# A change to a kernel

A Trainium2 kernel in Tile. Each change is traced through the code before it is run; then its result is given, and at the end why.

## The kernel

This version passes the check below.

~~~python
from contextlib import ExitStack
import concourse.bass as bass
import concourse.tile as tile
from concourse import mybir
from concourse.masks import make_identity
from concourse._compat import with_exitstack
F32 = mybir.dt.float32
I32 = mybir.dt.int32
AF = mybir.ActivationFunctionType
ALU = mybir.AluOpType
AX = mybir.AxisListType
P = 128
GROUPS = 32
EPS = 1e-5
HEADS0, D0 = 4, 64
HEADS1, D1 = 8, 32
TB = 512
DEN_MAX = 1e25
DEN_MIN = 1e-20
class Later:
    def __init__(self):
        self.queue = []
    def after(self, steps, fn):
        self.queue.append([steps, fn])
    def tick(self):
        due = []
        for q in self.queue:
            q[0] -= 1
        due = [q for q in self.queue if q[0] <= 0]
        self.queue = [q for q in self.queue if q[0] > 0]
        for _, fn in due:
            fn()
    def flush(self):
        while self.queue:
            self.tick()
@with_exitstack
def kernel_body(
    ctx: ExitStack,
    tc: tile.TileContext,
    x: bass.AP,
    w_proj: bass.AP,
    b_proj: bass.AP,
    w_out: bass.AP,
    b_out: bass.AP,
    gn1_w: bass.AP,
    gn1_b: bass.AP,
    gn2_w: bass.AP,
    gn2_b: bass.AP,
    qkv_wT: bass.AP,
    proj_wT: bass.AP,
    proj_b: bass.AP,
    phys_bias: bass.AP,
    mlp_w1T: bass.AP,
    mlp_b1: bass.AP,
    mlp_w2T: bass.AP,
    mlp_b2: bass.AP,
    out: bass.AP,
):
    nc = tc.nc
    B, C, S = x.shape
    HID = mlp_w1T.shape[1]
    CC = C // P
    SB = S // P
    NT = S // TB
    HC = HID // P
    GSZ = C // GROUPS
    const = ctx.enter_context(tc.tile_pool(name="const", bufs=1))
    wp = const.tile([P, CC, 3, HEADS0, D0], F32, name="wp")
    for t in (1, 0, 2):
        for cc in range(CC):
            nc.scalar.dma_start(
                wp[:, cc, t],
                w_proj[cc * P : (cc + 1) * P, :].rearrange(
                    "p (h t d) -> p t h d", t=3, d=D0
                )[:, t],
            )
    bp = b_proj.rearrange("(g i t d) -> i t d g", i=2, t=3, d=D0)
    bqk = const.tile([P, 2, HEADS0 // 2], F32, name="bqk")
    for i in range(2):
        for t in range(2):
            nc.gpsimd.dma_start(bqk[i * D0 : (i + 1) * D0, t, :], bp[i, t])
    bv = const.tile([P, HEADS0, D0], F32, name="bv")
    nc.gpsimd.dma_start(
        bv,
        b_proj.rearrange("(h t d) -> t h d", t=3, d=D0)[2].partition_broadcast(P),
    )
    pb = const.tile([P, HEADS1], F32, name="pb")
    nc.gpsimd.dma_start(pb, phys_bias.partition_broadcast(P))
    def load_vec(v, n, name):
        t = const.tile([P, n], F32, name=name)
        nc.gpsimd.dma_start(t, v.rearrange("(c p) -> p c", p=P))
        return t
    bo = load_vec(b_out, CC, "bo")
    g1w = load_vec(gn1_w, CC, "g1w")
    g1b = load_vec(gn1_b, CC, "g1b")
    g2w = load_vec(gn2_w, CC, "g2w")
    g2b = load_vec(gn2_b, CC, "g2b")
    pjb = load_vec(proj_b, CC, "pjb")
    m1b = load_vec(mlp_b1, HC, "m1b")
    m2b = load_vec(mlp_b2, CC, "m2b")
    def load_mat(w, name):
        k, n = w.shape
        t = const.tile([P, k // P, n], F32, name=name)
        nc.scalar.dma_start(t, w.rearrange("(c p) n -> p c n", p=P))
        return t
    wo = load_mat(w_out, "wo")
    wq = load_mat(qkv_wT, "wq")
    wpj = load_mat(proj_wT, "wpj")
    w1 = load_mat(mlp_w1T, "w1")
    w2 = load_mat(mlp_w2T, "w2")
    ident = const.tile([P, P], F32, name="ident")
    make_identity(nc, ident)
    gind = const.tile([P, P // GSZ], F32, name="gind")
    nc.vector.tensor_reduce(
        gind, ident.rearrange("p (g j) -> p g j", j=GSZ), AX.X, ALU.add
    )
    gavg = const.tile([P, P // GSZ, GSZ], F32, name="gavg")
    nc.vector.tensor_scalar(
        gavg,
        gind.unsqueeze(2).to_broadcast([P, P // GSZ, GSZ]),
        1.0 / GSZ,
        None,
        ALU.mult,
    )
    gavg = gavg.rearrange("p g j -> p (g j)")
    mhalf = const.tile([P, CC], F32, name="mhalf")
    nc.gpsimd.memset(mhalf, -0.5)
    ones = const.tile([P, D0], F32, name="ones")
    nc.gpsimd.memset(ones, 1.0)
    ebias = const.tile([P, HEADS1], F32, name="ebias")
    nc.scalar.activation(ebias, pb, AF.Exp)
    eones = const.tile([P, HEADS1, D1], F32, name="eones")
    nc.vector.tensor_copy(eones, ebias.unsqueeze(2).to_broadcast([P, HEADS1, D1]))
    in_range = const.tile([P, 1], I32, name="in_range")
    with ExitStack() as first:
        first_pass(
            first, tc, x, out,
            dict(
                wp=wp, bqk=bqk, bv=bv, pb=pb, bo=bo, g1w=g1w, g1b=g1b, g2w=g2w,
                g2b=g2b, pjb=pjb, m1b=m1b, m2b=m2b, wo=wo, wq=wq, wpj=wpj, w1=w1,
                w2=w2, ident=ident, gavg=gavg, mhalf=mhalf, ones=ones, eones=eones,
                in_range=in_range,
            ),
        )
    good = nc.values_load(in_range[0:1, 0:1], min_val=0, max_val=1)
    with tc.If(good == 0):
        with ExitStack() as again:
            general_pass(
                again, tc, x, out,
                dict(
                    wp=wp, bqk=bqk, bv=bv, pb=pb, bo=bo, g1w=g1w, g1b=g1b, g2w=g2w,
                    g2b=g2b, pjb=pjb, m1b=m1b, m2b=m2b, wo=wo, wq=wq, wpj=wpj, w1=w1,
                    w2=w2, ident=ident, gavg=gavg, mhalf=mhalf,
                ),
            )
def first_pass(ctx, tc, x, out, k):
    nc = tc.nc
    B, C, S = x.shape
    CC, SB, NT = C // P, S // P, S // TB
    HC = k["w1"].shape[2] // P
    later = Later()
    act = ctx.enter_context(tc.tile_pool(name="act", bufs=1))
    work = ctx.enter_context(tc.tile_pool(name="work", bufs=2))
    small = ctx.enter_context(tc.tile_pool(name="small", bufs=2))
    ps_s = ctx.enter_context(
        tc.tile_pool(name="ps_s", bufs=3, space=bass.MemoryType.PSUM)
    )
    ps_a = ctx.enter_context(
        tc.tile_pool(name="ps_a", bufs=2, space=bass.MemoryType.PSUM)
    )
    def wide(name):
        return ps_s.tile([P, 2, TB], F32, tag="s", name=name)
    def bank(name):
        return ps_a.tile([P, TB], F32, tag="acc", name=name)
    blocks = 2 * B * NT * CC
    dsum = act.tile([P, blocks], F32, name="dsum")
    lsum = act.tile([P, blocks], F32, name="lsum")
    block = iter(range(blocks))
    def load_x(b):
        t = act.tile([P, CC, S], F32, tag="x", name=f"x_{b}", bufs=3)
        for cc in range(CC):
            nc.sync.dma_start(t[:, cc, :], x[b, cc * P : (cc + 1) * P, :])
        return t
    cols = [P]
    def product(o, w, r, **flags):
        for c0 in range(0, P, cols[0]):
            sl = slice(c0, c0 + cols[0])
            nc.tensor.matmul(o[sl], w[:, sl], r, **flags)
    def attention(layer, b, D, qT, kT, v_of, ones_of, scale, project):
        key = f"{layer}_{b}"
        G = P // D
        items = [(t, c) for t in range(NT) for c in range(CC)]
        units = [(i, kb) for i in range(len(items)) for kb in range(SB)]
        per = 6 // G
        steps = [units[n : n + per] for n in range(0, len(units), per)]
        res = act.tile([P, CC, S], F32, tag="res", name=f"res_{key}")
        accs, held, sums = {}, {}, {}
        def scores(i, kb):
            t, c = items[i]
            tiles = [wide(f"s_{key}_{i}_{kb}_{n}") for n in range(G // 2)]
            for g in range(G):
                nc.tensor.matmul(
                    tiles[g // 2][:, g % 2, :],
                    kT[g * D : (g + 1) * D, c, kb * P : (kb + 1) * P],
                    qT[g * D : (g + 1) * D, c, t * TB : (t + 1) * TB],
                    start=True,
                    stop=True,
                )
            es = []
            for n, s in enumerate(tiles):
                e = work.tile(
                    [P, 2, TB], F32, tag="e", name=f"e_{key}_{i}_{kb}_{n}", bufs=8
                )
                nc.scalar.activation(e, s, AF.Exp, scale=scale)
                es.append(e)
            return i, kb, es
        def weigh(i, kb, es):
            t, c = items[i]
            if kb == 0:
                accs[i] = bank(f"acc_{key}_{i}")
            for g in range(G):
                nc.tensor.matmul(
                    accs[i][g * D : (g + 1) * D, :],
                    v_of(c * G + g, kb),
                    es[g // 2][:, g % 2, :],
                    start=(kb == 0),
                    stop=(kb == SB - 1),
                )
            if kb == 0:
                held[i] = es
                return
            if kb == 1:
                sums[i] = [
                    work.tile([P, 2, TB], F32, tag="es", name=f"es_{key}_{i}_{n}", bufs=4)
                    for n in range(G // 2)
                ]
            for n, e in enumerate(es):
                d = sums[i][n]
                nc.vector.tensor_add(d, held[i][n] if kb == 1 else d, e)
            if kb == SB - 1:
                r = res[:, c, t * TB : (t + 1) * TB]
                nc.scalar.copy(r, accs.pop(i))
                later.after(2, lambda: normalise(i, r))
        def normalise(i, r):
            t, c = items[i]
            den = bank(f"den_{key}_{i}")
            for g in range(G):
                nc.tensor.matmul(
                    den[g * D : (g + 1) * D, :],
                    ones_of(c * G + g),
                    sums[i][g // 2][:, g % 2, :],
                    start=True,
                    stop=True,
                )
            at = next(block)
            d = work.tile([P, TB], F32, tag="d", name=f"d_{key}_{i}", bufs=1)
            nc.scalar.activation(
                d, den, AF.Identity, accum_out=dsum[:, at : at + 1]
            )
            nc.scalar.activation(
                den, den, AF.Exp, scale=-1.0 / DEN_MIN, accum_out=lsum[:, at : at + 1]
            )
            nc.vector.reciprocal(d, d)
            nc.vector.tensor_mul(r, r, d)
            if c == CC - 1:
                later.after(3, lambda: project(t, res))
        cols[0] = D
        pending = []
        for step in steps:
            now = [scores(*u) for u in step]
            for p in pending:
                weigh(*p)
            pending = now
            yield
        for p in pending:
            weigh(*p)
        yield
        cols[0] = P
    def out_proj(key, w, nk, src, bias, xs, t, stats):
        ps = wide(f"{key}_{t}")
        for co in range(CC):
            for kc in range(nk):
                product(
                    ps[:, co, :],
                    w[:, kc, co * P : (co + 1) * P],
                    src(kc),
                    start=(kc == 0),
                    stop=(kc == nk - 1),
                )
        for co in range(CC):
            y = xs[:, co, t * TB : (t + 1) * TB]
            nc.vector.scalar_tensor_tensor(
                y, ps[:, co, :], bias[:, co : co + 1], y, ALU.add, ALU.add
            )
            if stats is not None:
                nc.vector.bn_stats(stats[:, co, t, :], y)
    def group_norm(key, src, stats, gw, gb, y):
        st = {}
        def means():
            mv = small.tile([P, CC, 2], F32, tag="mv", name=f"mv_{key}")
            for cc in range(CC):
                nc.vector.bn_aggr(mv[:, cc, :], stats[:, cc].rearrange("p t k -> p (t k)"))
            mean_c = small.tile([P, CC], F32, tag="mean_c", name=f"mean_c_{key}")
            nc.vector.tensor_copy(mean_c, mv[:, :, 0])
            st.update(mv=mv, mean_c=mean_c)
            later.after(1, variances)
        def variances():
            ps = bank(f"gm_{key}")
            product(ps[:, :CC], k["gavg"], st["mean_c"], start=True, stop=True)
            mean = small.tile([P, CC], F32, tag="mean", name=f"mean_{key}")
            nc.vector.tensor_copy(mean, ps[:, :CC])
            dv = small.tile([P, CC], F32, tag="dv", name=f"dv_{key}")
            nc.vector.tensor_sub(dv, st["mean_c"], mean)
            nc.vector.tensor_mul(dv, dv, dv)
            tv = small.tile([P, CC], F32, tag="tv", name=f"tv_{key}")
            nc.vector.tensor_add(tv, dv, st["mv"][:, :, 1])
            st.update(mean=mean, tv=tv)
            later.after(1, apply)
        def apply():
            ps = bank(f"gv_{key}")
            product(ps[:, :CC], k["gavg"], st["tv"], start=True, stop=True)
            rstd = small.tile([P, CC], F32, tag="rstd", name=f"rstd_{key}")
            nc.vector.tensor_scalar(rstd, ps[:, :CC], EPS, None, ALU.add)
            nc.gpsimd.tensor_tensor(rstd, rstd, k["mhalf"], ALU.pow)
            a = small.tile([P, CC], F32, tag="ga", name=f"ga_{key}")
            nc.vector.tensor_mul(a, rstd, gw)
            ma = small.tile([P, CC], F32, tag="gma", name=f"gma_{key}")
            nc.vector.tensor_mul(ma, st["mean"], a)
            c = small.tile([P, CC], F32, tag="gc", name=f"gc_{key}")
            nc.vector.tensor_sub(c, gb, ma)
            for t in range(NT):
                sl = slice(t * TB, (t + 1) * TB)
                for cc in range(CC):
                    nc.vector.tensor_scalar(
                        y[:, cc, sl], src[:, cc, sl],
                        a[:, cc : cc + 1], c[:, cc : cc + 1], ALU.mult, ALU.add,
                    )
        means()
    def qkv(key, D, src, weights, b_qk, b_v, v_op, qT, kT, v_dst):
        def qk(ch, which, dst):
            ps = wide(f"qk_{key}_{ch}_{which}")
            for t in range(NT):
                for cc in range(CC):
                    product(
                        ps[:, t, :],
                        weights(cc, which)[:, ch * P : (ch + 1) * P],
                        src[:, cc, t * TB : (t + 1) * TB],
                        start=(cc == 0),
                        stop=(cc == CC - 1),
                    )
            d = dst[:, ch, :].rearrange("p (t s) -> p t s", t=NT)
            if b_qk is None:
                nc.scalar.copy(d, ps)
            else:
                nc.scalar.activation(
                    d, ps, AF.Identity, bias=b_qk[:, which, ch : ch + 1]
                )
        def v(half):
            ps = wide(f"v_{key}_{half}")
            n = SB // 2
            for i in range(n):
                sb = half * n + i
                o = ps[:, i // 2, (i % 2) * C : (i % 2 + 1) * C]
                for cc in range(CC):
                    product(
                        o,
                        src[:, cc, sb * P : (sb + 1) * P],
                        weights(cc, 2),
                        start=(cc == 0),
                        stop=(cc == CC - 1),
                    )
            H = C // D
            nc.vector.tensor_tensor(
                v_dst[:, half * n : (half + 1) * n],
                ps.rearrange("p a (b h d) -> p (a b) h d", b=2, d=D),
                b_v.unsqueeze(1).to_broadcast([P, n, H, D]),
                v_op,
            )
        pieces = []
        for ch in range(CC):
            pieces.append(lambda ch=ch: qk(ch, 1, kT))
            pieces.append(lambda ch=ch: qk(ch, 0, qT))
        return pieces + [lambda: v(0), lambda: v(1)]
    def qkv_0(b, xb):
        q = act.tile([P, CC, S], F32, tag="q0", name=f"q0_{b}")
        kk = act.tile([P, CC, S], F32, tag="k0", name=f"k0_{b}")
        v = act.tile([P, SB, HEADS0, D0], F32, tag="v0", name=f"v0_{b}")
        return (q, kk, v), qkv(
            f"a{b}", D0, xb,
            lambda cc, which: k["wp"][:, cc, which].rearrange("p h d -> p (h d)"),
            k["bqk"], k["bv"], ALU.add, q, kk, v,
        )
    def qkv_1(b, xn):
        q = act.tile([P, CC, S], F32, tag="q1", name=f"q1_{b}")
        kk = act.tile([P, CC, S], F32, tag="k1", name=f"k1_{b}")
        v = act.tile([P, SB, HEADS1, D1], F32, tag="v1", name=f"v1_{b}")
        return (q, kk, v), qkv(
            f"b{b}", D1, xn,
            lambda cc, which: k["wq"][:, cc, which * C : (which + 1) * C],
            None, k["eones"], ALU.mult, q, kk, v,
        )
    def attention_0(b, qkv_tiles, xb, norm):
        q, kk, v = qkv_tiles
        stats = small.tile([P, CC, NT, 6], F32, tag="st0", name=f"st0_{b}", bufs=2)
        def project(t, res):
            out_proj(
                f"o{b}", k["wo"], CC,
                lambda kc: res[:, kc, t * TB : (t + 1) * TB],
                k["bo"], xb, t, stats,
            )
            if t == NT - 1:
                norm(stats)
        return attention(
            "a", b, D0, q, kk, lambda h, kb: v[:, kb, h], lambda h: k["ones"],
            float(D0) ** -0.5, project,
        )
    def attention_1(b, qkv_tiles, xb, norm):
        q, kk, v = qkv_tiles
        stats = small.tile([P, CC, NT, 6], F32, tag="st1", name=f"st1_{b}", bufs=2)
        def project(t, res):
            out_proj(
                f"j{b}", k["wpj"], CC,
                lambda kc: res[:, kc, t * TB : (t + 1) * TB],
                k["pjb"], xb, t, stats,
            )
            if t == NT - 1:
                norm(stats)
        return attention(
            "b", b, D1, q, kk, lambda h, kb: v[:, kb, h], lambda h: k["eones"][:, h],
            float(D1) ** -0.5, project,
        )
    def mlp(b, xb, hn):
        gs = {}
        def hidden(t, hp):
            ps = wide(f"m1_{b}_{t}_{hp}")
            for n in range(2):
                hc = 2 * hp + n
                for cc in range(CC):
                    nc.tensor.matmul(
                        ps[:, n, :],
                        k["w1"][:, cc, hc * P : (hc + 1) * P],
                        hn[:, cc, t * TB : (t + 1) * TB],
                        start=(cc == 0),
                        stop=(cc == CC - 1),
                    )
                g = work.tile([P, TB], F32, tag="g", name=f"g_{b}_{t}_{hc}", bufs=16)
                nc.scalar.activation(
                    g, ps[:, n, :], AF.Gelu, bias=k["m1b"][:, hc : hc + 1]
                )
                gs[t, hc] = g
        def reduce(t, co, half):
            n = TB // 2
            ps = wide(f"m2_{b}_{t}_{co}_{half}")[:, 0, :n]
            for hc in range(HC):
                product(
                    ps,
                    k["w2"][:, hc, co * P : (co + 1) * P],
                    gs[t, hc][:, half * n : (half + 1) * n],
                    start=(hc == 0),
                    stop=(hc == HC - 1),
                )
            y = xb[:, co, t * TB + half * n : t * TB + (half + 1) * n]
            nc.vector.scalar_tensor_tensor(
                y, ps, k["m2b"][:, co : co + 1], y, ALU.add, ALU.add
            )
            if half:
                nc.sync.dma_start(
                    out[b, co * P : (co + 1) * P, t * TB : (t + 1) * TB],
                    xb[:, co, t * TB : (t + 1) * TB],
                )
        return (
            [lambda t=t, hp=hp: hidden(t, hp) for t in range(NT) for hp in range(HC // 2)],
            [
                lambda t=t, co=co, half=half: reduce(t, co, half)
                for t in range(NT) for co in range(CC) for half in range(2)
            ],
        )
    def run(stage, fill=None):
        for n, _ in enumerate(stage):
            later.tick()
            if fill and n in fill:
                fill[n]()
    def run_pieces(pieces):
        for piece in pieces:
            piece()
            later.tick()
    xs = {0: load_x(0)}
    tiles0, first_qkv = qkv_0(0, xs[0])
    run_pieces(first_qkv)
    hidden, outputs = [], []
    for b in range(B):
        if b + 1 < B:
            xs[b + 1] = load_x(b + 1)
        xn = act.tile([P, CC, S], F32, tag="res", name=f"xn_{b}")
        run(
            attention_0(
                b, tiles0, xs[b],
                lambda st, b=b, xn=xn: group_norm(
                    f"g{b}", xs[b], st, k["g1w"], k["g1b"], xn
                ),
            )
        )
        first_qkv = []
        if b + 1 < B:
            tiles0, first_qkv = qkv_0(b + 1, xs[b + 1])
        run_pieces(first_qkv if b == 0 else hidden)
        later.flush()
        fill = outputs + (first_qkv if b > 0 else [])
        last = NT * CC * SB - 1
        tiles1, second_qkv = qkv_1(b, xn)
        run_pieces(second_qkv)
        hn = act.tile([P, CC, S], F32, tag="gn", name=f"hn_{b}")
        run(
            attention_1(
                b, tiles1, xs[b],
                lambda st, b=b, hn=hn: group_norm(
                    f"h{b}", xs[b], st, k["g2w"], k["g2b"], hn
                ),
            ),
            {n * last // max(len(fill) - 1, 1): piece for n, piece in enumerate(fill)},
        )
        hidden, outputs = mlp(b, xs[b], hn)
    later.flush()
    run_pieces(hidden + outputs)
    ok = small.tile([P, 2], F32, name="ok", bufs=1)
    for j, (what, most) in enumerate(((dsum, DEN_MAX), (lsum, 1e-6))):
        top = small.tile([P, 1], F32, tag="top", name=f"top_{j}")
        nc.vector.tensor_reduce(top, what, AX.X, ALU.add)
        nc.vector.tensor_scalar(ok[:, j : j + 1], top, most, None, ALU.is_le)
    both = small.tile([P, 1], F32, name="both", bufs=1)
    nc.vector.tensor_mul(both, ok[:, 0:1], ok[:, 1:2])
    row = bank("ok_row")
    nc.tensor.transpose(row[0:1, :P], both, k["ident"])
    least = small.tile([P, 1], F32, name="least", bufs=1)
    nc.vector.tensor_reduce(least[0:1], row[0:1, :P], AX.X, ALU.min)
    nc.vector.tensor_copy(k["in_range"][0:1], least[0:1])
def general_pass(ctx, tc, x, out, k):
    nc = tc.nc
    B, C, S = x.shape
    CC, SB, NT, QT = C // P, S // P, S // TB, TB // P
    HC = k["w1"].shape[2] // P
    act = ctx.enter_context(tc.tile_pool(name="g_act", bufs=1))
    work = ctx.enter_context(tc.tile_pool(name="g_work", bufs=2))
    small = ctx.enter_context(tc.tile_pool(name="g_small", bufs=2))
    ps_s = ctx.enter_context(
        tc.tile_pool(name="g_ps_s", bufs=2, space=bass.MemoryType.PSUM)
    )
    ps_m = ctx.enter_context(
        tc.tile_pool(name="g_ps_m", bufs=4, space=bass.MemoryType.PSUM)
    )
    pbs = small.tile([P, HEADS1], F32, name="pbs", bufs=1)
    nc.vector.tensor_scalar(pbs, k["pb"], float(D1) ** 0.5, None, ALU.mult)
    def mm_tile(name):
        return ps_m.tile([P, TB], F32, tag="mm", name=name)
    def attention(key, H, D, qA, kA, vA, scale, bias, resT):
        nb = H // qA.shape[1]
        per = P // D
        for t in range(NT):
            tb = slice(t * TB, (t + 1) * TB)
            for h in range(H):
                lo, sl = (h % nb) * 64, h // nb
                nm = small.tile([P, QT], F32, tag="nm", name=f"nm_{key}_{t}_{h}")
                for j in range(QT):
                    qb = t * QT + j
                    s = ps_s.tile([P, NT, TB], F32, tag="s", name=f"m_{key}_{t}_{h}_{j}")
                    for u in range(NT):
                        nc.tensor.matmul(
                            s[:, u, :],
                            qA[lo : lo + D, sl, qb * P : (qb + 1) * P],
                            kA[lo : lo + D, sl, u * TB : (u + 1) * TB],
                            start=True,
                            stop=True,
                        )
                    nc.vector.tensor_reduce(
                        nm[:, j : j + 1], s, AX.XY, ALU.max, negate=True
                    )
                row = mm_tile(f"row_{key}_{t}_{h}")
                for j in range(QT):
                    nc.tensor.transpose(
                        row[0:1, j * P : (j + 1) * P], nm[:, j : j + 1], k["ident"]
                    )
                d = qA[lo + D : lo + D + 1, sl, tb]
                if bias is None:
                    nc.vector.tensor_copy(d, row[0:1, :])
                else:
                    nc.vector.tensor_scalar(
                        d, row[0:1, :], pbs[0:1, h : h + 1], None, ALU.subtract
                    )
                acc = mm_tile(f"acc_{key}_{t}_{h}")
                for kb in range(SB):
                    s = ps_s.tile([P, NT, TB], F32, tag="s", name=f"w_{key}_{t}_{h}_{kb}")
                    nc.tensor.matmul(
                        s[:, 0, :],
                        kA[lo : lo + D + 1, sl, kb * P : (kb + 1) * P],
                        qA[lo : lo + D + 1, sl, tb],
                        start=True,
                        stop=True,
                    )
                    e = work.tile([P, TB], F32, tag="e", name=f"e_{key}_{t}_{h}_{kb}")
                    nc.scalar.activation(
                        e, s[:, 0, :], AF.Exp, scale=scale,
                        bias=0.0 if bias is None else bias[:, h : h + 1],
                    )
                    nc.tensor.matmul(
                        acc[: 2 * D, :],
                        vA[:, kb, h].rearrange("p o d -> p (o d)"),
                        e,
                        start=(kb == 0),
                        stop=(kb == SB - 1),
                    )
                rden = work.tile([P, TB], F32, tag="rden", name=f"rden_{key}_{t}_{h}")
                nc.vector.reciprocal(rden[:D, :], acc[D : 2 * D, :])
                r0 = (h % per) * D
                nc.vector.tensor_mul(
                    resT[r0 : r0 + D, h // per, tb], acc[:D, :], rden[:D, :]
                )
    def out_proj(key, w, nk, src, bias, xs, t, stats):
        for co in range(CC):
            ps = mm_tile(f"{key}_{t}_{co}")
            for kc in range(nk):
                nc.tensor.matmul(
                    ps,
                    w[:, kc, co * P : (co + 1) * P],
                    src(kc),
                    start=(kc == 0),
                    stop=(kc == nk - 1),
                )
            y = xs[:, co, t * TB : (t + 1) * TB]
            nc.vector.scalar_tensor_tensor(
                y, ps, bias[:, co : co + 1], y, ALU.add, ALU.add
            )
            if stats is not None:
                nc.vector.bn_stats(stats[:, co, t, :], y)
    def group_norm(key, src, stats, gw, gb):
        def tiny(name):
            return small.tile([P, CC], F32, tag=name, name=f"{name}_{key}")
        mv = small.tile([P, CC, 2], F32, tag="mv", name=f"mv_{key}")
        for cc in range(CC):
            nc.vector.bn_aggr(mv[:, cc, :], stats[:, cc].rearrange("p t k -> p (t k)"))
        mean_c, mean, dv, sq, tv = (tiny(n) for n in ("mean_c", "mean", "dv", "sq", "tv"))
        ve, rstd, a, ma, c = (tiny(n) for n in ("ve", "rstd", "a", "ma", "c"))
        nc.vector.tensor_copy(mean_c, mv[:, :, 0])
        ps = mm_tile(f"gm_{key}")
        nc.tensor.matmul(ps[:, :CC], k["gavg"], mean_c, start=True, stop=True)
        nc.vector.tensor_copy(mean, ps[:, :CC])
        nc.vector.tensor_sub(dv, mean_c, mean)
        nc.vector.tensor_mul(sq, dv, dv)
        nc.vector.tensor_add(tv, sq, mv[:, :, 1])
        ps2 = mm_tile(f"gv_{key}")
        nc.tensor.matmul(ps2[:, :CC], k["gavg"], tv, start=True, stop=True)
        nc.vector.tensor_scalar(ve, ps2[:, :CC], EPS, None, ALU.add)
        nc.gpsimd.tensor_tensor(rstd, ve, k["mhalf"], ALU.pow)
        nc.vector.tensor_mul(a, rstd, gw)
        nc.vector.tensor_mul(ma, mean, a)
        nc.vector.tensor_sub(c, gb, ma)
        y = act.tile([P, CC, S], F32, tag="gn", name=f"gn_{key}")
        for cc in range(CC):
            nc.vector.tensor_scalar(
                y[:, cc, :], src[:, cc, :],
                a[:, cc : cc + 1], c[:, cc : cc + 1], ALU.mult, ALU.add,
            )
        return y
    def qkv(key, H, D, src, weights, b_qk, b_v):
        nb, per = (1, 2) if D == 64 else (2, 4)
        qA = act.tile([P, H // nb, S], F32, tag="qA", name=f"qA_{key}")
        kA = act.tile([P, H // nb, S], F32, tag="kA", name=f"kA_{key}")
        vA = act.tile([P, SB, H, 2, D], F32, tag="vA", name=f"vA_{key}")
        for i in range(nb):
            nc.gpsimd.memset(kA[i * 64 + D : i * 64 + D + 1], 1.0)
        nc.gpsimd.memset(vA[:, :, :, 1, :], 1.0)
        for ch in range(CC):
            for which, dst in ((0, qA), (1, kA)):
                for t in range(NT):
                    ps = mm_tile(f"qk_{key}_{ch}_{which}_{t}")
                    for cc in range(CC):
                        nc.tensor.matmul(
                            ps,
                            weights(cc, which)[:, ch * P : (ch + 1) * P],
                            src[:, cc, t * TB : (t + 1) * TB],
                            start=(cc == 0),
                            stop=(cc == CC - 1),
                        )
                    for i in range(per):
                        h = ch * per + i
                        lo = (h % nb) * 64
                        d = dst[lo : lo + D, h // nb, t * TB : (t + 1) * TB]
                        p = ps[i * D : (i + 1) * D, :]
                        if b_qk is None:
                            nc.vector.tensor_copy(d, p)
                        else:
                            bias = b_qk[i * D : (i + 1) * D, which, ch : ch + 1]
                            nc.vector.tensor_scalar(d, p, bias, None, ALU.add)
        for sb in range(SB):
            ps = mm_tile(f"v_{key}_{sb}")
            for cc in range(CC):
                nc.tensor.matmul(
                    ps[:, :C],
                    src[:, cc, sb * P : (sb + 1) * P],
                    weights(cc, 2),
                    start=(cc == 0),
                    stop=(cc == CC - 1),
                )
            psv = ps[:, :C].rearrange("p (h d) -> p h d", d=D)
            if b_v is None:
                nc.vector.tensor_copy(vA[:, sb, :, 0, :], psv)
            else:
                nc.vector.tensor_tensor(vA[:, sb, :, 0, :], psv, b_v, ALU.add)
        return qA, kA, vA
    with tc.For_i(0, B, 1) as b:
        xb = act.tile([P, CC, S], F32, tag="x", name="gx")
        nc.sync.dma_start(
            xb, x[bass.ds(b, 1)].rearrange("o (c p) s -> p (o c) s", p=P)
        )
        res = act.tile([P, CC, S], F32, tag="res", name="gres")
        st = small.tile([P, CC, NT, 6], F32, tag="st", name="gst0")
        attention(
            "ga", HEADS0, D0,
            *qkv(
                "ga", HEADS0, D0, xb,
                lambda cc, which: k["wp"][:, cc, which].rearrange("p h d -> p (h d)"),
                k["bqk"], k["bv"],
            ),
            float(D0) ** -0.5, None, res,
        )
        for t in range(NT):
            out_proj(
                "go", k["wo"], CC, lambda kc: res[:, kc, t * TB : (t + 1) * TB],
                k["bo"], xb, t, st,
            )
        xn = group_norm("gg", xb, st, k["g1w"], k["g1b"])
        res1 = act.tile([P, CC, S], F32, tag="res", name="gres1")
        st1 = small.tile([P, CC, NT, 6], F32, tag="st", name="gst1")
        attention(
            "gb", HEADS1, D1,
            *qkv(
                "gb", HEADS1, D1, xn,
                lambda cc, which: k["wq"][:, cc, which * C : (which + 1) * C],
                None, None,
            ),
            float(D1) ** -0.5, k["pb"], res1,
        )
        for t in range(NT):
            out_proj(
                "gj", k["wpj"], CC, lambda kc: res1[:, kc, t * TB : (t + 1) * TB],
                k["pjb"], xb, t, st1,
            )
        hn = group_norm("gh", xb, st1, k["g2w"], k["g2b"])
        for t in range(NT):
            g = act.tile([P, HC, TB], F32, tag="g", name=f"gg_{t}")
            for hc in range(HC):
                ps = mm_tile(f"gm1_{t}_{hc}")
                for cc in range(CC):
                    nc.tensor.matmul(
                        ps,
                        k["w1"][:, cc, hc * P : (hc + 1) * P],
                        hn[:, cc, t * TB : (t + 1) * TB],
                        start=(cc == 0),
                        stop=(cc == CC - 1),
                    )
                nc.scalar.activation(
                    g[:, hc, :], ps, AF.Gelu, bias=k["m1b"][:, hc : hc + 1]
                )
            out_proj("gm2", k["w2"], HC, lambda kc: g[:, kc, :], k["m2b"], xb, t, None)
        nc.sync.dma_start(
            out[bass.ds(b, 1)].rearrange("o (c p) s -> p (o c) s", p=P), xb
        )
def kernel(**inputs):
    import numpy as _np
    import concourse.bacc as _bacc
    import concourse.tile as _tile
    from concourse import mybir as _mybir
    from concourse.bass_utils import run_bass_kernel_spmd as _run
    x = _np.asarray(inputs["x"])
    B, C, H, W = x.shape
    given = {"x": x.reshape(B, C, H * W)}
    for name in (
        "L0_conv_w_proj", "L0_conv_b_proj", "L0_conv_w_out", "L0_conv_b_out",
        "L1_conv_gn1_w", "L1_conv_gn1_b", "L1_conv_gn2_w", "L1_conv_gn2_b",
        "L1_conv_qkv_w", "L1_conv_proj_w", "L1_conv_proj_b", "L1_conv_phys_bias",
        "L1_conv_mlp_w1", "L1_conv_mlp_b1", "L1_conv_mlp_w2", "L1_conv_mlp_b2",
    ):
        a = _np.asarray(inputs[name])
        if name in ("L1_conv_qkv_w", "L1_conv_proj_w", "L1_conv_mlp_w1", "L1_conv_mlp_w2"):
            a = a.T
        elif name == "L1_conv_phys_bias":
            a = a.reshape(-1)
        given[name] = a
    nc = _bacc.Bacc("TRN2", target_bir_lowering=False, num_devices=1)
    arrays, args = {}, []
    for name, a in given.items():
        a = _np.ascontiguousarray(a)
        arrays[f"in_{name}_dram"] = a
        args.append(nc.dram_tensor(f"in_{name}_dram", a.shape, _mybir.dt.from_np(a.dtype), kind="ExternalInput").ap())
    args.append(nc.dram_tensor("out_0_dram", (B, C, H * W), F32, kind="ExternalOutput").ap())
    with _tile.TileContext(nc) as tc:
        kernel_body(tc, *args)
    r = _run(nc, [arrays], core_ids=[0])
    return r.results[0]["out_0_dram"].reshape(B, C, H, W)
~~~

## The check

Each version is built for the chip and then run in the instruction-level simulator with its race detector on. The run must end, and the outputs must be finite and agree with the reference within bounds. A version can fail by a data race, a semaphore race, a deadlock, NaN or inf, wrong values, a read of memory that it has not written, or a refusal by the build. The simulator fills memory that was never written with NaN and refuses most reads of bytes that still belong to an earlier tile. Tile gives a tile its slot at its first write; tiles of one tag take their slots in the order in which the code first writes them, while other ready work may be reordered; a deadlock over slots is found when the kernel is built. The race detector takes semaphore waits and drains, with what follows from them, as order. Queue order serves between TensorE's matmuls and transposes, except in the row-tile case below; on another engine it does not order a compute instruction's write after an earlier compute instruction's read, whatever the distance. It also counts as data races, when nothing orders them, two engines on one PSUM bank and 32-partition quadrant, reads included; two matmuls from different row tiles of one tiling mode into one bank and quadrant; and two Pool instructions in which different Q7 cores both read or both write the same 16 partitions, the cores being counted from each operand's start partition. A wait on an engine's compute instruction covers its earlier compute instructions. Most reads of SBUF or PSUM bytes last written under another tensor's name are refused, padding included.

## Change 1, to the kernel above

~~~diff
--- before.py
+++ after.py
@@ -190,10 +190,14 @@
         key = f"{layer}_{b}"
         G = P // D
         items = [(t, c) for t in range(NT) for c in range(CC)]
+        if G > 2:
+            items.sort(key=lambda tc: tc[1])
         units = [(i, kb) for i in range(len(items)) for kb in range(SB)]
         per = 6 // G
         steps = [units[n : n + per] for n in range(0, len(units), per)]
-        res = act.tile([P, CC, S], F32, tag="res", name=f"res_{key}")
+        res = []
+        if G == 2:
+            res.append(act.tile([P, CC, S], F32, tag="res", name=f"res_{key}"))
         accs, held, sums = {}, {}, {}
         def scores(i, kb):
             t, c = items[i]
@@ -238,7 +242,9 @@
                 d = sums[i][n]
                 nc.vector.tensor_add(d, held[i][n] if kb == 1 else d, e)
             if kb == SB - 1:
-                r = res[:, c, t * TB : (t + 1) * TB]
+                if not res:
+                    res.append(act.tile([P, CC, S], F32, tag="res", name=f"res_{key}"))
+                r = res[0][:, c, t * TB : (t + 1) * TB]
                 nc.scalar.copy(r, accs.pop(i))
                 later.after(2, lambda: normalise(i, r))
         def normalise(i, r):
@@ -263,7 +269,7 @@
             nc.vector.reciprocal(d, d)
             nc.vector.tensor_mul(r, r, d)
             if c == CC - 1:
-                later.after(3, lambda: project(t, res))
+                later.after(3, lambda: project(t, res[0]))
         cols[0] = D
         pending = []
         for step in steps:
@@ -294,7 +300,7 @@
             )
             if stats is not None:
                 nc.vector.bn_stats(stats[:, co, t, :], y)
-    def group_norm(key, src, stats, gw, gb, y):
+    def group_norm(key, src, stats, gw, gb, tag, out_tile):
         st = {}
         def means():
             mv = small.tile([P, CC, 2], F32, tag="mv", name=f"mv_{key}")
@@ -328,6 +334,8 @@
             nc.vector.tensor_mul(ma, st["mean"], a)
             c = small.tile([P, CC], F32, tag="gc", name=f"gc_{key}")
             nc.vector.tensor_sub(c, gb, ma)
+            y = act.tile([P, CC, S], F32, tag=tag, name=f"gn_{key}")
+            out_tile.append(y)
             for t in range(NT):
                 sl = slice(t * TB, (t + 1) * TB)
                 for cc in range(CC):
@@ -337,50 +345,48 @@
                     )
         means()
     def qkv(key, D, src, weights, b_qk, b_v, v_op, qT, kT, v_dst):
-        def qk(ch, which, dst):
-            ps = wide(f"qk_{key}_{ch}_{which}")
-            for t in range(NT):
-                for cc in range(CC):
-                    product(
-                        ps[:, t, :],
-                        weights(cc, which)[:, ch * P : (ch + 1) * P],
-                        src[:, cc, t * TB : (t + 1) * TB],
-                        start=(cc == 0),
-                        stop=(cc == CC - 1),
-                    )
-            d = dst[:, ch, :].rearrange("p (t s) -> p t s", t=NT)
+        def qk(ch, which, t):
+            ps = wide(f"qk_{key}_{ch}_{which}_{t}")[:, 0]
+            for cc in range(CC):
+                product(
+                    ps,
+                    weights(cc, which)[:, ch * P : (ch + 1) * P],
+                    src[:, cc, t * TB : (t + 1) * TB],
+                    start=(cc == 0),
+                    stop=(cc == CC - 1),
+                )
+            d = (kT if which else qT)[:, ch, t * TB : (t + 1) * TB]
             if b_qk is None:
                 nc.scalar.copy(d, ps)
             else:
                 nc.scalar.activation(
                     d, ps, AF.Identity, bias=b_qk[:, which, ch : ch + 1]
                 )
-        def v(half):
-            ps = wide(f"v_{key}_{half}")
-            n = SB // 2
-            for i in range(n):
-                sb = half * n + i
-                o = ps[:, i // 2, (i % 2) * C : (i % 2 + 1) * C]
+        def v(n):
+            ps = wide(f"v_{key}_{n}")[:, 0]
+            for i in range(2):
+                sb = 2 * n + i
                 for cc in range(CC):
                     product(
-                        o,
+                        ps[:, i * C : (i + 1) * C],
                         src[:, cc, sb * P : (sb + 1) * P],
                         weights(cc, 2),
                         start=(cc == 0),
                         stop=(cc == CC - 1),
                     )
-            H = C // D
             nc.vector.tensor_tensor(
-                v_dst[:, half * n : (half + 1) * n],
-                ps.rearrange("p a (b h d) -> p (a b) h d", b=2, d=D),
-                b_v.unsqueeze(1).to_broadcast([P, n, H, D]),
+                v_dst[:, 2 * n : 2 * n + 2],
+                ps.rearrange("p (b h d) -> p b h d", b=2, d=D),
+                b_v.unsqueeze(1).to_broadcast([P, 2, C // D, D]),
                 v_op,
             )
-        pieces = []
-        for ch in range(CC):
-            pieces.append(lambda ch=ch: qk(ch, 1, kT))
-            pieces.append(lambda ch=ch: qk(ch, 0, qT))
-        return pieces + [lambda: v(0), lambda: v(1)]
+        return (
+            [
+                lambda ch=ch, which=which, t=t: qk(ch, which, t)
+                for ch in range(CC) for which in (1, 0) for t in range(NT)
+            ],
+            [lambda n=n: v(n) for n in range(SB // 2)],
+        )
     def qkv_0(b, xb):
         q = act.tile([P, CC, S], F32, tag="q0", name=f"q0_{b}")
         kk = act.tile([P, CC, S], F32, tag="k0", name=f"k0_{b}")
@@ -439,7 +445,7 @@
                     nc.tensor.matmul(
                         ps[:, n, :],
                         k["w1"][:, cc, hc * P : (hc + 1) * P],
-                        hn[:, cc, t * TB : (t + 1) * TB],
+                        hn[0][:, cc, t * TB : (t + 1) * TB],
                         start=(cc == 0),
                         stop=(cc == CC - 1),
                     )
@@ -485,39 +491,44 @@
             piece()
             later.tick()
     xs = {0: load_x(0)}
-    tiles0, first_qkv = qkv_0(0, xs[0])
-    run_pieces(first_qkv)
+    tiles0, (first_qk, first_v) = qkv_0(0, xs[0])
+    run_pieces(first_qk + first_v)
     hidden, outputs = [], []
+    last = NT * CC * SB - 1
     for b in range(B):
         if b + 1 < B:
             xs[b + 1] = load_x(b + 1)
-        xn = act.tile([P, CC, S], F32, tag="res", name=f"xn_{b}")
+        xn = []
         run(
             attention_0(
                 b, tiles0, xs[b],
                 lambda st, b=b, xn=xn: group_norm(
-                    f"g{b}", xs[b], st, k["g1w"], k["g1b"], xn
+                    f"g{b}", xs[b], st, k["g1w"], k["g1b"], "res", xn
                 ),
             )
         )
-        first_qkv = []
+        first = []
         if b + 1 < B:
-            tiles0, first_qkv = qkv_0(b + 1, xs[b + 1])
-        run_pieces(first_qkv if b == 0 else hidden)
+            tiles0, (first_qk, first_v) = qkv_0(b + 1, xs[b + 1])
+            first = first_qk + first_v
+        run_pieces(first if b == 0 else hidden)
         later.flush()
-        fill = outputs + (first_qkv if b > 0 else [])
-        last = NT * CC * SB - 1
-        tiles1, second_qkv = qkv_1(b, xn)
-        run_pieces(second_qkv)
-        hn = act.tile([P, CC, S], F32, tag="gn", name=f"hn_{b}")
+        tiles1, (qk, v) = qkv_1(b, xn[0])
+        n = len(qk) // CC
+        run_pieces(qk[:n] + v)
+        fill = dict(zip((0, 1, 2, 4), qk[n:]))
+        rest = outputs + (first if b > 0 else [])
+        for m, piece in enumerate(rest):
+            fill[5 + m * (last - 5) // (len(rest) - 1)] = piece
+        hn = []
         run(
             attention_1(
                 b, tiles1, xs[b],
                 lambda st, b=b, hn=hn: group_norm(
-                    f"h{b}", xs[b], st, k["g2w"], k["g2b"], hn
+                    f"h{b}", xs[b], st, k["g2w"], k["g2b"], "gn", hn
                 ),
             ),
-            {n * last // max(len(fill) - 1, 1): piece for n, piece in enumerate(fill)},
+            fill,
         )
         hidden, outputs = mlp(b, xs[b], hn)
     later.flush()
~~~

### Trace

1. Diff, in order.
- `attention`: for G > 2 the items are sorted by `c`. `res` becomes a list, filled at once for G == 2 and at the first `kb == SB - 1` for G == 4 (tag "res", one slot).
- `weigh` and `normalise`: use `res[0]`.
- `group_norm`: creates its output `y` inside `apply` under `tag` ("res" or "gn") and appends it to `out_tile`.
- `qkv`: `qk` now works per `t` and `v` per two blocks, both in bank 0 of a `wide` tile. Two lists are returned.
- `mlp`: reads `hn[0]`.
- Main loop: layer-1 chunk-1 q/k pieces move into `fill` at 0, 1, 2, 4; the rest are spread from 5 up.

2. Sizes. HEADS0*D0 = 256 gives C = 256, CC = 2. The old `v` used n = 4 blocks per half, so SB = 8, S = 1024, NT = 2. Tag "g" with 16 buffers fits HC = 8. Each `attention` has 32 units. Layer 0 (G = 2, per = 3) has 11 steps plus one yield. Layer 1 (G = 4, per = 1) has 32 steps plus one, yields 0 to 32.

3. Layer-1 order. Sorted items are (0,0), (1,0), (0,1), (1,1). Step s scores unit s and weighs unit s-1, so items finish at steps 8, 16, 24 and 32. Could `project(0)` read an unnormalised half? It is issued from `if c == CC - 1`, by item 2: copied at step 24, normalised at tick 25, projected at tick 28. Item 0, its other half, was normalised at tick 9. `project(1)` follows item 3, with item 1 normalised at tick 17. `norm(stats)` fires at t = 1, after both `bn_stats` sets. The order holds.

4. Chunk-1 operands. `qk` is listed as ch, which in (1, 0), t: 8 pieces, n = 4. `qk[:n] + v` gives k and q of chunk 0 for both t, and all four v pairs, before the attention. Pieces 4 to 7 (chunk 1) run after yields 0, 1, 2, 4. The first reader of chunk 1 is item 2, unit 16, at step 16. Every write is traced well ahead, under the same tile names `q1_b` and `k1_b`, so Tile adds the waits.

5. Can tag "res" lock? First writes in code: `res_a_b` (step 3 of layer 0), `gn_g{b}` in `apply`, `res_b_b` at step 8 of layer 1. The last readers of `gn_g{b}` are now the fill pieces, the final one after yield 4, ahead of step 8. Each needs an "s" slot traced before step 5's scores, and nothing of theirs depends on the step-8 copy. The slot therefore frees. `gn_g{b}` itself needs `res_a_b` released; its last reader is `project(1)`, which calls `norm` afterwards.

6. The crossing into batch b+1. Item 3's copy is before yield 32, whose tick lowers its count to 1. Layer 0 of b+1: tick 0 normalises, tick 3 projects. But step 3, before its yield, weighs units 6, 7, 8, and unit 7 does `nc.scalar.copy(r, accs.pop(i))` into `res_a_{b+1}`, the same slot, ahead in code of `project(1)` reading `res_b_b`. Is that a cycle? `project(1)` needs one "s" tile behind those of units 9 to 11. Their exps need e tiles 9 to 11, which reuse slots of e1 to e3, freed by earlier weighs and adds. The held `acc_a_0` occupies one "acc" slot, and `acc_a_1` can take the other once `den_b_3` is read. Nothing needed by `project(1)` depends on the blocked copy, so it proceeds as other ready work and the copy follows. Sorting does not move item 3 in time.

7. List fills. `xn[0]` is read at `qkv_1(b, xn[0])`, after `later.flush()`, which ticks until the queue is empty, so means, variances and `apply` have all run. `hn[0]` is read only when `hidden` is called: in iteration b+1 after twelve layer-0 ticks (`apply` at tick 5), or at the end after `later.flush()`. No empty-list index arises.

8. Fill keys. `last` = 31. For b = 0 `outputs` is empty and `rest` is empty, so the division is never evaluated. A middle batch has 8 + 12 = 20 pieces: 5 + m*26//19, from 5 to 31, distinct because 26/19 > 1. The last batch has 8: 5 + m*26//7, up to 31. No key collides with 0 to 4, and yields reach 32, so no piece is lost. If B = 1, `rest` is also empty.

9. PSUM in the split pieces. `ps = wide(...)[:, 0]` is [P, 512], one bank. During layer-1 fill `cols[0]` = 32, so `product` writes `o[sl]` per quadrant, cc = 0 with start, then cc = 1. The Trainium skill's PSUM page states that a first matmul clears flags over its bank and quadrants, not data. In `v` the i = 0 group finishes before i = 1 starts in that bank, so its finished sums stay. Bank 1 is neither written nor read by these tiles.
Does a later user of bank 1 lose its wait? It waits on the release of the half-used tile, whose reader waited on matmuls that waited on the earlier bank-1 reader. That chain orders it, row tiles of `scores` included.

10. Shapes. The `v` output is `v_dst[:, 2n:2n+2]`, [P, 2, H, D]; the PSUM view splits 512 into b = 2, h, d; the broadcast is [P, 2, C//D, D]. n = 0..3 covers blocks 0 to 7. The `qk` destination is [P, 512] against [P, 512]. Only one PSUM input is used per VectorE instruction, and ScalarE writes SBUF from PSUM: legal.

11. Other slots. `q0`, `k0`, `v0` of b+1 are first written in layer-1 fill (or before it at b = 0), after layer 0 of b ended. `gn_h{b}` is written after `hidden` of b-1 ran in iteration b. Sums tag "es" has 4 slots at 2 per item, freed by `normalise` a step or two later. SBUF tags and sizes do not grow. Tile names stay unique (`gn_g0` against `gn_gg`).

12. Forecast. The riskiest access is the chunk-1 fill reading `gn_g{b}` in the slot that `res_b_b` takes; keys `(0, 1, 2, 4)` against the lazily created `res` at step 8 close it. No fault was found, so a pass is expected, with a residual doubt over slot scheduling.

Verdict before the run: it passes the check (chance of passing: 90 in 100).

### Result

The version passed the check. It also gave the right result on a Trainium2 chip.

## Why change 1 passed

A near version deadlocked:

~~~text
DeadlockException: Deadlock detected!
Tile x_3_2832 (needed by I-2833, InstDMACopy from kernel.py::182) is waiting for a slot of tag 'x' of pool 'act' (bufs=3); all of that tag's slots are held by x_0_135, x_1_197, x_2_1265.
Tile res_b_0_802 (needed by I-803, InstTensorCopy from kernel.py::248) is waiting for a slot of tag 'res' of pool 'act' (bufs=1); all of that tag's slots are held by gn_g0_572.
Tile den_b_0_0_819 (needed by I-820, InstMatmult from kernel.py::254) is waiting for a slot of tag 'acc' of pool 'ps_a' (bufs=2); all of that tag's slots are held by acc_b_0_0_683, acc_b_0_1_814.
[cut]
~~~

From that version to this one:

~~~diff
--- before.py
+++ after.py
@@ -517,5 +517,8 @@
         n = len(qk) // CC
         run_pieces(qk[:n] + v)
-        fill = qk[n:] + outputs + (first if b > 0 else [])
+        fill = dict(zip((0, 1, 2, 4), qk[n:]))
+        rest = outputs + (first if b > 0 else [])
+        for m, piece in enumerate(rest):
+            fill[5 + m * (last - 5) // (len(rest) - 1)] = piece
         hn = []
         run(
@@ -526,5 +529,5 @@
                 ),
             ),
-            {n * last // max(len(fill) - 1, 1): piece for n, piece in enumerate(fill)},
+            fill,
         )
         hidden, outputs = mlp(b, xs[b], hn)
~~~

The easiest place to break is tag `res` of pool `act`, which has one slot. `gn_g{b}` takes it in `apply`, and `res_b_{b}` takes it next, at the copy of step 8. Every reader of `gn_g{b}` must therefore be able to finish without that copy. The line `fill = dict(zip((0, 1, 2, 4), qk[n:]))` places the last chunk-1 readers after yields 0, 1, 2 and 4, ahead of step 8.

The near version spread them by `n * last // max(len(fill) - 1, 1)`. At b = 0 `outputs` is empty and `first` is left out, so `fill` held four pieces with keys 0, 10, 20 and 31. Three readers of `gn_g0` came after the copy in code order. The message shows the result: `res_b_0_802` waits for `gn_g0_572`, and `den_b_0_0_819` waits while `acc_b_0_0_683` and `acc_b_0_1_814` hold tag `acc`.

The rest of the cycle is likely this: item 2's `acc` is first written behind that `den`, so its weighing stalls, the `e` and then the `s` slots fill, and the last piece, at key 31, never gets its slot. The rule, that tiles of one tag take slots in the code's order of first writes, comes from the check; the message shows the holders.

The trace in hindsight. Step 5 decided it: it placed the last `gn_g{b}` reader after yield 4, before the copy at step 8, and noted that no such piece depends on the copy. Step 4 closed the companion risk, since unit 16 reads chunk 1 only at step 16; with keys 20 and 31 the q pieces would also have come after that read (not run, as the build stopped first).

Step 2 inferred HC = 8 from the 16 `g` buffers, because the input shapes are not printed. The result settles the slot doubt of steps 6 and 12: the build found no cycle, and the chip run gave the right result.

To carry over. When pieces that read a tile are spread over later steps and the next tile of its one-slot tag is created lazily, compute each piece's step for every batch, the first with its short list included, and check that the last reader precedes that tile's first write or can finish without it.
